# A change to a kernel

A Trainium2 kernel in Tile for eight cores. Each change is traced through the code before it is run; then its result is given, and at the end why.

## The inputs

From the reference program:

~~~python
kernel_name = 'mk_recurrent_d1_jaxref_r4_5c8bf4'
~~~

The reference program's inputs, by name, type and shape, before any split over the cores:

~~~text
L0_attn_x: bfloat16 [8, 512, 256]
L0_attn_W1q: bfloat16 [256, 256]
L0_attn_b1q: bfloat16 [256]
L0_attn_W2q: bfloat16 [256, 256]
L0_attn_b2q: bfloat16 [256]
L0_attn_W1k: bfloat16 [256, 256]
L0_attn_b1k: bfloat16 [256]
L0_attn_W2k: bfloat16 [256, 256]
L0_attn_b2k: bfloat16 [256]
L0_attn_W1v: bfloat16 [256, 256]
L0_attn_b1v: bfloat16 [256]
L0_attn_W2v: bfloat16 [256, 256]
L0_attn_b2v: bfloat16 [256]
L0_attn_ln_w: bfloat16 [256]
L0_attn_ln_b: bfloat16 [256]
L0_ffn_W1: bfloat16 [1024, 256]
L0_ffn_b1: bfloat16 [1024]
L0_ffn_W2: bfloat16 [256, 1024]
L0_ffn_b2: bfloat16 [256]
~~~

## The kernel

This version passes the check below.

~~~python
import concourse.bass as bass
from concourse import mybir
from concourse.libnrt import (
    PhysicalAddress,
    get_dma_mask_from_physical,
    logical_to_physical_core_id,
)
BF = mybir.dt.bfloat16
F32 = mybir.dt.float32
ACTF = mybir.ActivationFunctionType
ALU = mybir.AluOpType
AX = mybir.AxisListType
ENG = mybir.EngineType
P = 128
ALL = [list(range(8))]
SCALE = float(1.0 / (256.0 * 512.0) ** 0.5)
CHIP = ("core_a", "core_b", "hbm")
DIE = ("core_b", "hbm")
PIECES = [(0, 0, 128), (1, 0, 128), (2, 0, 64), (2, 64, 128), (3, 0, 64), (3, 64, 128)]
def input_shard_spec():
    return {
        "L0_attn_x": (CHIP, None, None),
        "L0_ffn_W1": (DIE, None),
        "L0_ffn_W2": (None, DIE),
        "L0_ffn_b1": (DIE,),
    }
def kernel(tc, ins, outs):
    nc = tc.nc
    out = outs[0]
    x = ins["L0_attn_x"]
    with (
        tc.sbuf_pool(name="const", bufs=1) as const,
        tc.sbuf_pool(name="work", bufs=2) as work,
        tc.psum_pool(name="ps", bufs=6) as psum,
        tc.psum_pool(name="pst", bufs=2) as psumt,
    ):
        def tile(shape, dt, name):
            return const.tile(shape, dt, name=name)
        xs = tile([P, 4, 256], BF, "xs")
        wsh = tile([P, 2, 2, 256], BF, "wsh")
        W1 = {n: tile([P, 2, 256], BF, f"w1{n}") for n in "qkv"}
        W2 = {n: tile([P, 2, 256], BF, f"w2{n}") for n in "qkv"}
        browA = tile([8, P], BF, "browA")
        browB = tile([4, P], BF, "browB")
        b2v = tile([P, 256], BF, "b2v")
        b2z = tile([P, 256], BF, "b2z")
        lnw = tile([P, 256], BF, "lnw")
        lnb = tile([P, 256], BF, "lnb")
        every = tile([5, 2], F32, "every")
        own1 = tile([P, 2, 258], BF, "own1")
        own2 = tile([P, 2, 256], BF, "own2")
        all1 = tile([P, 3, 2, 258], BF, "all1")
        all2 = tile([P, 3, 2, 256], BF, "all2")
        recv = [tile([P, 8, 256], BF, f"recv{t}") for t in range(4)]
        def row(key, r):
            return ins[key].rearrange("(k p) -> k p", p=P) if r else ins[key].rearrange("(o c) -> o c", o=1)
        def wld(key):
            return ins[key].rearrange("(k p) c -> p k c", p=P)
        nc.vector.memset(every[:], 1e-5 * 262144.0)
        with (
            tc.collective(replica_groups=ALL, shared_outs=[every[:], all1[:], all2[:]] + [r[:] for r in recv], sems=3 + len(PIECES)) as cc,
            tc.manual_schedule(engines={ENG.PE, ENG.DVE, ENG.Activation, ENG.SP, ENG.Pool}),
        ):
            def spread(parts, one):
                for arm in tc.SwitchCoreId([ENG.Pool], n=256):
                    base = arm.logical - arm.logical % 8
                    rank = arm.logical % 8
                    par = arm.node_id_4 & 1
                    mates = [rank - rank % 4 + (rank + d) % 4 for d in (1, 2, 3)]
                    phys = {r: logical_to_physical_core_id(base + r, par, trn_type="TRN2") for r in mates + [rank]}
                    pa = {r: PhysicalAddress.from_phys(phys[r], node_id=arm.node_id_4) for r in mates}
                    emask = 0xFFFF
                    for r in mates:
                        emask &= get_dma_mask_from_physical(phys[rank], phys[r])
                    for at, sem in parts:
                        if one:
                            dsts = [bass.Dst(at((rank - r) % 4), rid=pa[r].rid, pnc=pa[r].pnc, write_sem=sem.sem) for r in mates]
                            cc.remote_dma_fused([bass.RemoteDMATransfer(dma_engine_mask=emask & -emask, src=bass.Src(at(0)), dsts=dsts)])
                        else:
                            for r in mates:
                                cc.remote_dma(at((rank - r) % 4), at(0), remote_sem=sem, pid=pa[r].pnc, routing_id=pa[r].rid, dma_engine_mask=emask)
            nc.gpsimd.memset(b2z[:], 0.0)
            xr = x[0].rearrange("(t p) c -> p t c", p=P)
            nc.sync.dma_start(out=xs[:, 0:2, :], in_=xr[:, 0:2, :])
            nc.scalar.dma_start(out=xs[:, 2:4, :], in_=xr[:, 2:4, :])
            nc.sync.dma_start(out=wsh[:, 0], in_=wld("L0_ffn_W1"))
            nc.scalar.dma_start(out=wsh[:, 1], in_=wld("L0_ffn_W2"))
            nc.scalar.preload_act_table(ACTF.Gelu)
            nc.sync.dma_start(out=W1["q"][:], in_=wld("L0_attn_W1q"))
            for i, n in enumerate("qkv"):
                nc.sync.dma_start(out=browA[2 * i : 2 * i + 2, :], in_=row(f"L0_attn_b1{n}", 1))
            nc.sync.dma_start(out=W1["k"][:], in_=wld("L0_attn_W1k"))
            nc.sync.dma_start(out=browA[6:8, :], in_=row("L0_ffn_b1", 1))
            nc.sync.dma_start(out=W1["v"][:], in_=wld("L0_attn_W1v"))
            nc.sync.dma_start(out=W2["q"][:], in_=wld("L0_attn_W2q"))
            nc.sync.dma_start(out=browB[0:2, :], in_=row("L0_attn_b2q", 1))
            nc.sync.dma_start(out=W2["k"][:], in_=wld("L0_attn_W2k"))
            nc.sync.dma_start(out=browB[2:4, :], in_=row("L0_attn_b2k", 1))
            nc.sync.dma_start(out=W2["v"][:], in_=wld("L0_attn_W2v"))
            nc.sync.dma_start(out=b2v[:], in_=row("L0_attn_b2v", 0).broadcast_to([P, 256]))
            nc.sync.dma_start(out=lnw[:], in_=row("L0_attn_ln_w", 0).broadcast_to([P, 256]))
            nc.sync.dma_start(out=lnb[:], in_=row("L0_attn_ln_b", 0).broadcast_to([P, 256]))
            nc.sync.dma_start(out=b2z[0:1, :], in_=row("L0_ffn_b2", 0))
            warm = tile([P, 512], BF, "warm")
            nc.vector.memset(warm[:], 0.0)
            mhalf = tile([P, 4], F32, "mhalf")
            nc.vector.memset(mhalf[:], -0.5)
            ones = tile([P, P], F32, "ones")
            nc.vector.memset(ones[:], 1.0 / 262144.0)
            row0 = tile([P, P], BF, "row0")
            nc.gpsimd.memset(row0[:], 0.0)
            nc.gpsimd.memset(row0[0:1, :], 1.0)
            onec = tile([P, 1], F32, "onec")
            nc.vector.memset(onec[:], 1.0)
            ident = tile([P, P], BF, "ident")
            nc.gpsimd.memset(ident[:], 1.0)
            nc.gpsimd.affine_select(out=ident[:], in_=ident[:], compare_op=ALU.is_equal, fill=0.0, base=0, pattern=[[-1, P]], channel_multiplier=1)
            mask = tile([P, P], F32, "mask")
            nc.gpsimd.memset(mask[:], SCALE)
            nc.gpsimd.affine_select(out=mask[:], in_=mask[:], compare_op=ALU.is_ge, fill=0.0, base=0, pattern=[[1, P]], channel_multiplier=-1)
            def spin(n):
                for _ in range(n):
                    pw = psum.tile([P, 512], F32, name="pw", tag="ps")
                    nc.tensor.matmul(pw[:], warm[:, 0:P], warm[:], start=True, stop=True)
            st = tile([P, 4, 6], F32, "st")
            mv = tile([P, 4, 2], F32, "mv")
            ve = tile([P, 4], F32, "ve")
            rstd = tile([P, 4], F32, "rstd")
            xn = tile([P, 4, 256], BF, "xn")
            xnT = tile([P, 2, 512], BF, "xnT")
            def ln_aggr(g):
                sl = slice(2 * g, 2 * g + 2)
                for t in (2 * g, 2 * g + 1):
                    nc.vector.bn_aggr(out=mv[:, t, :], in_=st[:, t, :])
                nc.vector.tensor_scalar(out=ve[:, sl], in0=mv[:, sl, 1], scalar1=1e-5, scalar2=None, op0=ALU.add)
                nc.gpsimd.tensor_tensor(out=rstd[:, sl], in0=ve[:, sl], in1=mhalf[:, sl], op=ALU.pow)
            xnp = {}
            def ln_norm(g):
                for t in (2 * g, 2 * g + 1):
                    nc.vector.tensor_scalar(out=xn[:, t, :], in0=xs[:, t, :], scalar1=mv[:, t, 0:1], scalar2=rstd[:, t : t + 1], op0=ALU.subtract, op1=ALU.mult)
                pt = psumt.tile([P, 2, 2, P], BF, name="ptx", tag="pt")
                for t in range(2):
                    for k in range(2):
                        nc.tensor.transpose(pt[:, k, t, :], xn[:, 2 * g + t, k * P : (k + 1) * P], ident[:])
                xnp[g] = pt
            def ln_evac(g):
                nc.vector.tensor_copy(xnT[:, :, g * 256 : (g + 1) * 256], xnp[g][:].rearrange("p k t c -> p k (t c)"))
            spin(9)
            for t in (0, 1):
                nc.vector.bn_stats(out=st[:, t, :], in_=xs[:, t, :])
            ln_aggr(0)
            for t in (2, 3):
                nc.vector.bn_stats(out=st[:, t, :], in_=xs[:, t, :])
            asum = tile([P, 2], F32, "asum")
            junk = tile([P, 512], BF, "junk")
            for i in range(2):
                nc.scalar.activation(out=junk[:], in_=wsh[:, i].rearrange("p a b -> p (a b)"), func=ACTF.Abs, accum_out=asum[:, i : i + 1])
            pg = psumt.tile([1, 2], F32, name="pg", tag="pt")
            nc.tensor.matmul(pg[:], onec[:], asum[:], start=True, stop=True)
            ln_norm(0)
            ln_aggr(1)
            nc.vector.tensor_copy(every[0:1, :], pg[:])
            spread([(lambda sl: every[sl : sl + 1, :], cc.sems[0])], True)
            ln_evac(0)
            ptw = psumt.tile([P, 2, 512], BF, name="ptw", tag="pt")
            for b in range(2):
                for k in range(2):
                    nc.tensor.transpose(ptw[:, b, k * P : (k + 1) * P], wsh[:, 0, b, k * P : (k + 1) * P], ident[:])
                for k in range(2):
                    nc.tensor.transpose(ptw[:, b, 256 + k * P : 256 + (k + 1) * P], wsh[:, 1, k, b * P : (b + 1) * P], ident[:])
            wT = tile([P, 2, 512], BF, "wT")
            nc.scalar.copy(wT[:], ptw[:])
            h = {n: tile([P, 2, 512], BF, f"h{n}") for n in "qkv"}
            hp = {}
            def layer1(g, ns="qkv"):
                for n in ns:
                    for m in range(2):
                        if g == 0:
                            hp[n, m] = psum.tile([P, 512], F32, name="ps", tag="ps")
                        for k in range(2):
                            nc.tensor.matmul(hp[n, m][:, g * 256 : (g + 1) * 256], W1[n][:, k, m * P : (m + 1) * P], xnT[:, k, g * 256 : (g + 1) * 256], start=k == 0, stop=k == 1)
            layer1(0, "qk")
            ln_norm(1)
            ln_evac(1)
            layer1(0, "v")
            pbA = psumt.tile([P, 8], BF, name="pbA", tag="pt")
            nc.tensor.transpose(pbA[:], browA[:], ident[:8, :8])
            bA = tile([P, 8], F32, "bA")
            nc.vector.tensor_copy(bA[:], pbA[:])
            nc.vector.tensor_copy(own1[:, :, 256], pbA[:, 6:8])
            nc.vector.memset(own1[:, :, 257], 0.0)
            layer1(1, "q")
            pbB = psumt.tile([P, 4], BF, name="pbB", tag="pt")
            nc.tensor.transpose(pbB[:], browB[:], ident[:4, :4])
            bB = tile([P, 4], F32, "bB")
            nc.vector.tensor_copy(bB[:], pbB[:])
            cc.wait_inc(cc.sems[0], 3, acquire=[every[:]])
            pgs = psumt.tile([P, 2], F32, name="pgs", tag="pt")
            nc.tensor.matmul(pgs[:], ones[0:5, :], every[:], start=True, stop=True)
            gam = tile([P, 2], F32, "gam")
            nc.vector.reciprocal(out=gam[:], in_=pgs[:])
            for i in range(2):
                w = wT[:, :, i * 256 : (i + 1) * 256]
                nc.vector.tensor_scalar(out=w, in0=w, scalar1=gam[:, i : i + 1], scalar2=192.0, op0=ALU.mult, op1=ALU.add)
                nc.vector.tensor_scalar(out=w, in0=w, scalar1=193.0, scalar2=191.0, op0=ALU.min, op1=ALU.max)
                nc.vector.tensor_scalar(out=(own2 if i else own1)[:, :, 0:256], in0=w, scalar1=192.0, scalar2=None, op0=ALU.subtract)
            spread([(lambda sl: all1[:, sl - 1] if sl else own1[:], cc.sems[1]), (lambda sl: all2[:, sl - 1] if sl else own2[:], cc.sems[2])], False)
            layer1(1, "kv")
            for i, n in enumerate("qkv"):
                for m in range(2):
                    nc.scalar.activation(out=h[n][:, m, :], in_=hp[n, m][:], func=ACTF.Gelu, bias=bA[:, 2 * i + m : 2 * i + m + 1], scale=1.0)
            qk = {n: tile([P, 2, 512], BF, f"{n}T") for n in "qk"}
            def layer2(n, on_act):
                for m in range(2):
                    ps = psum.tile([P, 512], F32, name="ps", tag="ps")
                    for k in range(2):
                        nc.tensor.matmul(ps[:], W2[n][:, k, m * P : (m + 1) * P], h[n][:, k, :], start=k == 0, stop=k == 1)
                    b = bB[:, 2 * "qk".index(n) + m : 2 * "qk".index(n) + m + 1]
                    if m in on_act:
                        nc.scalar.activation(out=qk[n][:, m, :], in_=ps[:], func=ACTF.Identity, bias=b, scale=1.0)
                    else:
                        nc.vector.tensor_scalar(out=qk[n][:, m, :], in0=ps[:], scalar1=b, scalar2=None, op0=ALU.add)
            hf = tile([P, 8, 512], BF, "hf")
            layer2("q", ())
            pown = []
            for f in range(2):
                ps = psumt.tile([P, 512], F32, name="pown", tag="pt")
                for k in range(2):
                    nc.tensor.matmul(ps[:], own1[:, f, k * P : (k + 1) * P], xnT[:, k, :], start=k == 0, stop=k == 1)
                pown.append(ps)
            def own_relu(f):
                nc.scalar.activation(out=hf[:, f, :], in_=pown[f][:], func=ACTF.Relu, bias=own1[:, f, 256:257], scale=1.0)
            own_relu(0)
            layer2("k", (1,))
            own_relu(1)
            v = tile([P, 4, 256], BF, "v")
            for g in range(2):
                ps = psum.tile([P, 2, 256], F32, name="ps", tag="ps")
                for t in range(2):
                    tt = 2 * g + t
                    for k in range(2):
                        nc.tensor.matmul(ps[:, t, :], h["v"][:, k, tt * P : (tt + 1) * P], W2["v"][:, k, :], start=k == 0, stop=k == 1)
                nc.vector.tensor_tensor(out=v[:, 2 * g : 2 * g + 2, :], in0=ps[:], in1=b2v[:, None, :].broadcast_to([P, 2, 256]), op=ALU.add)
            sT = tile([P, 4, 512], BF, "sT")
            for j in range(4):
                w = 512 - j * P
                ps = psum.tile([P, 512], F32, name="ps", tag="ps")
                for k in range(2):
                    nc.tensor.matmul(ps[:, :w], qk["k"][:, k, j * P : (j + 1) * P], qk["q"][:, k, j * P :], start=k == 0, stop=k == 1)
                nc.vector.tensor_tensor(out=sT[:, j, j * P : (j + 1) * P], in0=ps[:, :P], in1=mask[:], op=ALU.mult)
                if w > P:
                    nc.scalar.activation(out=sT[:, j, (j + 1) * P :], in_=ps[:, P:w], func=ACTF.Copy, scale=SCALE)
            def ffn1(lo, hi, fs, on_dve=()):
                gs = slice(lo, hi)
                for f in fs:
                    w = all1[:, f // 2 - 1, f % 2]
                    ps = psum.tile([P, hi - lo], F32, name="ps", tag="ps")
                    for k in range(2):
                        nc.tensor.matmul(ps[:], w[:, k * P : (k + 1) * P], xnT[:, k, gs], start=k == 0, stop=k == 1)
                    b = w[:, 256:257]
                    if f in on_dve:
                        nc.vector.tensor_scalar(out=hf[:, f, gs], in0=ps[:], scalar1=b, scalar2=0.0, op0=ALU.add, op1=ALU.max)
                    else:
                        nc.scalar.activation(out=hf[:, f, gs], in_=ps[:], func=ACTF.Relu, bias=b, scale=1.0)
            zs = {}
            def ffn2(t):
                ps = psum.tile([P, 256], F32, name="ps", tag="ps")
                nc.tensor.matmul(ps[:], row0[:], b2z[:], start=True, stop=False)
                for f in range(8):
                    w = all2[:, f // 2 - 1, f % 2, :] if f >= 2 else own2[:, f, :]
                    nc.tensor.matmul(ps[:], hf[:, f, t * P : (t + 1) * P], w, start=False, stop=f == 7)
                zs[t] = ps
            def silu(t):
                ps = zs[t]
                zs[t] = work.tile([P, 256], BF, name="gt", tag="gt")
                nc.scalar.activation(out=zs[t][:], in_=ps[:], func=ACTF.Silu)
            def fmul(t):
                nc.vector.tensor_tensor(out=zs[t][:], in0=zs[t][:], in1=s[:, t, :], op=ALU.mult)
            def fadd(t):
                nc.vector.tensor_tensor(out=recv[t][:, 0, :], in0=zs[t][:], in1=xs[:, t, :], op=ALU.add)
            def phys_of(arm):
                base = arm.logical - arm.logical % 8
                return [logical_to_physical_core_id(base + r, arm.node_id_4 & 1, trn_type="TRN2") for r in range(8)]
            def send(arm, pieces):
                rank = arm.logical % 8
                if rank == 0:
                    return
                phys = phys_of(arm)
                pa = PhysicalAddress.from_phys(phys[0], node_id=arm.node_id_4)
                dmask = get_dma_mask_from_physical(phys[rank], phys[0])
                for t, lo, hi in pieces:
                    buf = recv[t]
                    cc.remote_dma(buf[lo:hi, rank, :], buf[lo:hi, 0, :], remote_sem=cc.sems[3 + PIECES.index((t, lo, hi))], pid=pa.pnc, routing_id=pa.rid, dma_engine_mask=dmask)
            ost = tile([P, 4, 6], F32, "ost")
            omv = tile([P, 4, 2], F32, "omv")
            ove = tile([P, 4], F32, "ove")
            orstd = tile([P, 4], F32, "orstd")
            s = tile([P, 4, 256], BF, "s")
            ops = {}
            def att(i):
                ps = (psumt if i < 2 else psum).tile([P, 256], F32, name="po", tag="pt" if i < 2 else "ps")
                ops[i] = ps
                for j in range(i + 1):
                    nc.tensor.matmul(ps[:], sT[:, j, i * P : (i + 1) * P], v[:, j, :], start=j == 0, stop=j == i)
            def obn(ts):
                for i in ts:
                    nc.vector.bn_stats(out=ost[:, i, :], in_=ops[i][:])
            def ostats(ts):
                for i in ts:
                    nc.vector.bn_aggr(out=omv[:, i, :], in_=ost[:, i, :])
                sl = slice(ts[0], ts[-1] + 1)
                nc.vector.tensor_scalar(out=ove[:, sl], in0=omv[:, sl, 1], scalar1=1e-5, scalar2=None, op0=ALU.add)
                nc.gpsimd.tensor_tensor(out=orstd[:, sl], in0=ove[:, sl], in1=mhalf[:, sl], op=ALU.pow)
                for i in ts:
                    nc.vector.scalar_tensor_tensor(out=s[:, i, :], in0=ops[i][:], scalar=omv[:, i, 0:1], in1=lnw[:], op0=ALU.subtract, op1=ALU.mult)
            def oscale(i):
                nc.vector.scalar_tensor_tensor(out=s[:, i, :], in0=s[:, i, :], scalar=orstd[:, i : i + 1], in1=lnb[:], op0=ALU.mult, op1=ALU.add)
            cc.wait_inc(cc.sems[1], 48, acquire=[all1[:]])
            ffn1(0, 256, range(2, 8), (4,))
            nc.scalar.preload_act_table(ACTF.Silu)
            for i in range(4):
                att(i)
            cc.wait_inc(cc.sems[2], 48, acquire=[all2[:]])
            ffn2(0)
            silu(0)
            obn((0, 1))
            ostats((0, 1))
            oscale(0)
            fmul(0)
            oscale(1)
            fadd(0)
            for arm in tc.SwitchCoreId([ENG.Pool], n=256):
                send(arm, PIECES[:1])
            ffn2(1)
            silu(1)
            obn((2, 3))
            fmul(1)
            ffn1(256, 512, range(2, 8))
            fadd(1)
            ostats((2, 3))
            ffn2(2)
            oscale(2)
            silu(2)
            fmul(2)
            oscale(3)
            fadd(2)
            ffn2(3)
            silu(3)
            fmul(3)
            fadd(3)
            ov = out.rearrange("b (t p) c -> t p b c", p=P)
            for arm in tc.SwitchCoreId([ENG.Pool, ENG.SP], n=256):
                send(arm, PIECES[1:])
                if arm.logical % 8 == 0:
                    inc = sum(get_dma_mask_from_physical(r, phys_of(arm)[0]).bit_count() for r in phys_of(arm)[1:])
                    for i, (t, lo, hi) in enumerate(PIECES):
                        cc.wait_inc(cc.sems[3 + i], inc, acquire=[recv[t][lo:hi]])
                        nc.sync.dma_start(out=ov[t, lo:hi], in_=recv[t][lo:hi])
~~~

## The check

Each version is built for the chip and then run in the instruction-level simulator with its race detector on. The run must end, and the outputs must be finite and agree with the reference within bounds. A version can fail by a data race, a semaphore race, a deadlock, NaN or inf, wrong values, a read of memory that it has not written, or a refusal by the build. The simulator fills memory that was never written with NaN and refuses most reads of bytes that still belong to an earlier tile. Tile gives a tile its slot at its first write; tiles of one tag take their slots in the order in which the code first writes them, while other ready work may be reordered; a deadlock over slots is found when the kernel is built. The race detector takes semaphore waits and drains, with what follows from them, as order. Queue order serves between TensorE's matmuls and transposes, except in the row-tile case below; on another engine it does not order a compute instruction's write after an earlier compute instruction's read, whatever the distance. It also counts as data races, when nothing orders them, two engines on one PSUM bank and 32-partition quadrant, reads included; two matmuls from different row tiles of one tiling mode into one bank and quadrant; and two Pool instructions in which different Q7 cores both read or both write the same 16 partitions, the cores being counted from each operand's start partition. A wait on an engine's compute instruction covers its earlier compute instructions. Most reads of SBUF or PSUM bytes last written under another tensor's name are refused, padding included.

## Change 1, to the kernel above

~~~diff
--- before.py
+++ after.py
@@ -31,8 +31,7 @@
     with (
         tc.sbuf_pool(name="const", bufs=1) as const,
         tc.sbuf_pool(name="work", bufs=2) as work,
-        tc.psum_pool(name="ps", bufs=6) as psum,
-        tc.psum_pool(name="pst", bufs=2) as psumt,
+        tc.psum_pool(name="ps", bufs=8) as psum,
     ):
         def tile(shape, dt, name):
             return const.tile(shape, dt, name=name)
@@ -40,8 +39,8 @@
         wsh = tile([P, 2, 2, 256], BF, "wsh")
         W1 = {n: tile([P, 2, 256], BF, f"w1{n}") for n in "qkv"}
         W2 = {n: tile([P, 2, 256], BF, f"w2{n}") for n in "qkv"}
-        browA = tile([8, P], BF, "browA")
-        browB = tile([4, P], BF, "browB")
+        b1 = tile([P, 6], BF, "b1")
+        b2 = tile([P, 4], BF, "b2")
         b2v = tile([P, 256], BF, "b2v")
         b2z = tile([P, 256], BF, "b2z")
         lnw = tile([P, 256], BF, "lnw")
@@ -52,8 +51,10 @@
         all1 = tile([P, 3, 2, 258], BF, "all1")
         all2 = tile([P, 3, 2, 256], BF, "all2")
         recv = [tile([P, 8, 256], BF, f"recv{t}") for t in range(4)]
-        def row(key, r):
-            return ins[key].rearrange("(k p) -> k p", p=P) if r else ins[key].rearrange("(o c) -> o c", o=1)
+        def row(key):
+            return ins[key].rearrange("(o c) -> o c", o=1)
+        def col(key):
+            return ins[key].rearrange("(k p) -> p k", p=P)
         def wld(key):
             return ins[key].rearrange("(k p) c -> p k c", p=P)
         nc.vector.memset(every[:], 1e-5 * 262144.0)
@@ -86,21 +87,18 @@
             nc.sync.dma_start(out=wsh[:, 0], in_=wld("L0_ffn_W1"))
             nc.scalar.dma_start(out=wsh[:, 1], in_=wld("L0_ffn_W2"))
             nc.scalar.preload_act_table(ACTF.Gelu)
-            nc.sync.dma_start(out=W1["q"][:], in_=wld("L0_attn_W1q"))
             for i, n in enumerate("qkv"):
-                nc.sync.dma_start(out=browA[2 * i : 2 * i + 2, :], in_=row(f"L0_attn_b1{n}", 1))
-            nc.sync.dma_start(out=W1["k"][:], in_=wld("L0_attn_W1k"))
-            nc.sync.dma_start(out=browA[6:8, :], in_=row("L0_ffn_b1", 1))
-            nc.sync.dma_start(out=W1["v"][:], in_=wld("L0_attn_W1v"))
-            nc.sync.dma_start(out=W2["q"][:], in_=wld("L0_attn_W2q"))
-            nc.sync.dma_start(out=browB[0:2, :], in_=row("L0_attn_b2q", 1))
-            nc.sync.dma_start(out=W2["k"][:], in_=wld("L0_attn_W2k"))
-            nc.sync.dma_start(out=browB[2:4, :], in_=row("L0_attn_b2k", 1))
+                nc.sync.dma_start(out=W1[n][:], in_=wld(f"L0_attn_W1{n}"))
+                nc.sync.dma_start(out=b1[:, 2 * i : 2 * i + 2], in_=col(f"L0_attn_b1{n}"))
+            nc.sync.dma_start(out=own1[:, :, 256], in_=col("L0_ffn_b1"))
+            for i, n in enumerate("qk"):
+                nc.sync.dma_start(out=W2[n][:], in_=wld(f"L0_attn_W2{n}"))
+                nc.sync.dma_start(out=b2[:, 2 * i : 2 * i + 2], in_=col(f"L0_attn_b2{n}"))
             nc.sync.dma_start(out=W2["v"][:], in_=wld("L0_attn_W2v"))
-            nc.sync.dma_start(out=b2v[:], in_=row("L0_attn_b2v", 0).broadcast_to([P, 256]))
-            nc.sync.dma_start(out=lnw[:], in_=row("L0_attn_ln_w", 0).broadcast_to([P, 256]))
-            nc.sync.dma_start(out=lnb[:], in_=row("L0_attn_ln_b", 0).broadcast_to([P, 256]))
-            nc.sync.dma_start(out=b2z[0:1, :], in_=row("L0_ffn_b2", 0))
+            nc.sync.dma_start(out=b2v[:], in_=row("L0_attn_b2v").broadcast_to([P, 256]))
+            nc.sync.dma_start(out=lnw[:], in_=row("L0_attn_ln_w").broadcast_to([P, 256]))
+            nc.sync.dma_start(out=lnb[:], in_=row("L0_attn_ln_b").broadcast_to([P, 256]))
+            nc.sync.dma_start(out=b2z[0:1, :], in_=row("L0_ffn_b2"))
             warm = tile([P, 512], BF, "warm")
             nc.vector.memset(warm[:], 0.0)
             mhalf = tile([P, 4], F32, "mhalf")
@@ -112,6 +110,7 @@
             nc.gpsimd.memset(row0[0:1, :], 1.0)
             onec = tile([P, 1], F32, "onec")
             nc.vector.memset(onec[:], 1.0)
+            nc.vector.memset(own1[:, :, 257], 0.0)
             ident = tile([P, P], BF, "ident")
             nc.gpsimd.memset(ident[:], 1.0)
             nc.gpsimd.affine_select(out=ident[:], in_=ident[:], compare_op=ALU.is_equal, fill=0.0, base=0, pattern=[[-1, P]], channel_multiplier=1)
@@ -129,110 +128,105 @@
             xn = tile([P, 4, 256], BF, "xn")
             xnT = tile([P, 2, 512], BF, "xnT")
             def ln_aggr(g):
-                sl = slice(2 * g, 2 * g + 2)
                 for t in (2 * g, 2 * g + 1):
                     nc.vector.bn_aggr(out=mv[:, t, :], in_=st[:, t, :])
-                nc.vector.tensor_scalar(out=ve[:, sl], in0=mv[:, sl, 1], scalar1=1e-5, scalar2=None, op0=ALU.add)
+            def ln_rstd(g, eng):
+                sl = slice(2 * g, 2 * g + 2)
+                eng.tensor_scalar(out=ve[:, sl], in0=mv[:, sl, 1], scalar1=1e-5, scalar2=None, op0=ALU.add)
                 nc.gpsimd.tensor_tensor(out=rstd[:, sl], in0=ve[:, sl], in1=mhalf[:, sl], op=ALU.pow)
             xnp = {}
-            def ln_norm(g):
-                for t in (2 * g, 2 * g + 1):
-                    nc.vector.tensor_scalar(out=xn[:, t, :], in0=xs[:, t, :], scalar1=mv[:, t, 0:1], scalar2=rstd[:, t : t + 1], op0=ALU.subtract, op1=ALU.mult)
-                pt = psumt.tile([P, 2, 2, P], BF, name="ptx", tag="pt")
-                for t in range(2):
-                    for k in range(2):
-                        nc.tensor.transpose(pt[:, k, t, :], xn[:, 2 * g + t, k * P : (k + 1) * P], ident[:])
-                xnp[g] = pt
-            def ln_evac(g):
-                nc.vector.tensor_copy(xnT[:, :, g * 256 : (g + 1) * 256], xnp[g][:].rearrange("p k t c -> p k (t c)"))
-            spin(9)
-            for t in (0, 1):
-                nc.vector.bn_stats(out=st[:, t, :], in_=xs[:, t, :])
-            ln_aggr(0)
-            for t in (2, 3):
-                nc.vector.bn_stats(out=st[:, t, :], in_=xs[:, t, :])
+            def ln_norm(t):
+                nc.vector.tensor_scalar(out=xn[:, t, :], in0=xs[:, t, :], scalar1=mv[:, t, 0:1], scalar2=rstd[:, t : t + 1], op0=ALU.subtract, op1=ALU.mult)
+            def ln_tr(t):
+                xnp[t] = psum.tile([P, 2, P], BF, name="ptx", tag="ps")
+                for k in range(2):
+                    nc.tensor.transpose(xnp[t][:, k, :], xn[:, t, k * P : (k + 1) * P], ident[:])
+            def ln_evac(t):
+                nc.vector.tensor_copy(xnT[:, :, t * P : (t + 1) * P], xnp[t][:])
+            spin(7)
+            ptw = psum.tile([P, 2, 512], BF, name="ptw", tag="ps")
+            for b in range(2):
+                for k in range(2):
+                    nc.tensor.transpose(ptw[:, b, k * P : (k + 1) * P], wsh[:, 0, b, k * P : (k + 1) * P], ident[:])
+            for b in range(2):
+                for k in range(2):
+                    nc.tensor.transpose(ptw[:, b, 256 + k * P : 256 + (k + 1) * P], wsh[:, 1, k, b * P : (b + 1) * P], ident[:])
             asum = tile([P, 2], F32, "asum")
             junk = tile([P, 512], BF, "junk")
             for i in range(2):
                 nc.scalar.activation(out=junk[:], in_=wsh[:, i].rearrange("p a b -> p (a b)"), func=ACTF.Abs, accum_out=asum[:, i : i + 1])
-            pg = psumt.tile([1, 2], F32, name="pg", tag="pt")
+            wT = tile([P, 2, 512], BF, "wT")
+            nc.scalar.copy(wT[:], ptw[:])
+            for t in range(2):
+                nc.vector.bn_stats(out=st[:, t, :], in_=xs[:, t, :])
+            ln_aggr(0)
+            ln_rstd(0, nc.vector)
+            for t in range(2, 4):
+                nc.vector.bn_stats(out=st[:, t, :], in_=xs[:, t, :])
+            ln_aggr(1)
+            ln_rstd(1, nc.gpsimd)
+            for t in range(2):
+                ln_norm(t)
+                ln_tr(t)
+            for t in range(2):
+                ln_evac(t)
+            pg = psum.tile([1, 2], F32, name="pg", tag="ps")
             nc.tensor.matmul(pg[:], onec[:], asum[:], start=True, stop=True)
-            ln_norm(0)
-            ln_aggr(1)
             nc.vector.tensor_copy(every[0:1, :], pg[:])
             spread([(lambda sl: every[sl : sl + 1, :], cc.sems[0])], True)
-            ln_evac(0)
-            ptw = psumt.tile([P, 2, 512], BF, name="ptw", tag="pt")
-            for b in range(2):
-                for k in range(2):
-                    nc.tensor.transpose(ptw[:, b, k * P : (k + 1) * P], wsh[:, 0, b, k * P : (k + 1) * P], ident[:])
-                for k in range(2):
-                    nc.tensor.transpose(ptw[:, b, 256 + k * P : 256 + (k + 1) * P], wsh[:, 1, k, b * P : (b + 1) * P], ident[:])
-            wT = tile([P, 2, 512], BF, "wT")
-            nc.scalar.copy(wT[:], ptw[:])
             h = {n: tile([P, 2, 512], BF, f"h{n}") for n in "qkv"}
             hp = {}
-            def layer1(g, ns="qkv"):
-                for n in ns:
-                    for m in range(2):
-                        if g == 0:
-                            hp[n, m] = psum.tile([P, 512], F32, name="ps", tag="ps")
-                        for k in range(2):
-                            nc.tensor.matmul(hp[n, m][:, g * 256 : (g + 1) * 256], W1[n][:, k, m * P : (m + 1) * P], xnT[:, k, g * 256 : (g + 1) * 256], start=k == 0, stop=k == 1)
-            layer1(0, "qk")
-            ln_norm(1)
-            ln_evac(1)
-            layer1(0, "v")
-            pbA = psumt.tile([P, 8], BF, name="pbA", tag="pt")
-            nc.tensor.transpose(pbA[:], browA[:], ident[:8, :8])
-            bA = tile([P, 8], F32, "bA")
-            nc.vector.tensor_copy(bA[:], pbA[:])
-            nc.vector.tensor_copy(own1[:, :, 256], pbA[:, 6:8])
-            nc.vector.memset(own1[:, :, 257], 0.0)
-            layer1(1, "q")
-            pbB = psumt.tile([P, 4], BF, name="pbB", tag="pt")
-            nc.tensor.transpose(pbB[:], browB[:], ident[:4, :4])
-            bB = tile([P, 4], F32, "bB")
-            nc.vector.tensor_copy(bB[:], pbB[:])
+            def layer1(n, m, lo, hi):
+                if lo == 0:
+                    hp[n, m] = psum.tile([P, 512], F32, name="ps", tag="ps")
+                for k in range(2):
+                    nc.tensor.matmul(hp[n, m][:, lo:hi], W1[n][:, k, m * P : (m + 1) * P], xnT[:, k, lo:hi], start=k == 0, stop=k == 1)
+            def gelu(n, m, lo, hi):
+                c = 2 * "qkv".index(n) + m
+                nc.scalar.activation(out=h[n][:, m, lo:hi], in_=hp[n, m][:, lo:hi], func=ACTF.Gelu, bias=b1[:, c : c + 1], scale=1.0)
+            for n in "qk":
+                for m in range(2):
+                    layer1(n, m, 0, 256)
+                    gelu(n, m, 0, 256)
+            for t in range(2, 4):
+                ln_norm(t)
+                ln_tr(t)
+            for t in range(2, 4):
+                ln_evac(t)
+            for n in "qk":
+                for m in range(2):
+                    layer1(n, m, 256, 512)
+                    gelu(n, m, 256, 512)
+            for m in range(2):
+                layer1("v", m, 0, 512)
+                gelu("v", m, 0, 512)
             cc.wait_inc(cc.sems[0], 3, acquire=[every[:]])
-            pgs = psumt.tile([P, 2], F32, name="pgs", tag="pt")
+            pgs = psum.tile([P, 2], F32, name="pgs", tag="ps")
             nc.tensor.matmul(pgs[:], ones[0:5, :], every[:], start=True, stop=True)
             gam = tile([P, 2], F32, "gam")
             nc.vector.reciprocal(out=gam[:], in_=pgs[:])
-            for i in range(2):
+            def quant(i):
                 w = wT[:, :, i * 256 : (i + 1) * 256]
                 nc.vector.tensor_scalar(out=w, in0=w, scalar1=gam[:, i : i + 1], scalar2=192.0, op0=ALU.mult, op1=ALU.add)
                 nc.vector.tensor_scalar(out=w, in0=w, scalar1=193.0, scalar2=191.0, op0=ALU.min, op1=ALU.max)
                 nc.vector.tensor_scalar(out=(own2 if i else own1)[:, :, 0:256], in0=w, scalar1=192.0, scalar2=None, op0=ALU.subtract)
+            quant(0)
             spread([(lambda sl: all1[:, sl - 1] if sl else own1[:], cc.sems[1]), (lambda sl: all2[:, sl - 1] if sl else own2[:], cc.sems[2])], False)
-            layer1(1, "kv")
-            for i, n in enumerate("qkv"):
-                for m in range(2):
-                    nc.scalar.activation(out=h[n][:, m, :], in_=hp[n, m][:], func=ACTF.Gelu, bias=bA[:, 2 * i + m : 2 * i + m + 1], scale=1.0)
             qk = {n: tile([P, 2, 512], BF, f"{n}T") for n in "qk"}
             def layer2(n, on_act):
                 for m in range(2):
                     ps = psum.tile([P, 512], F32, name="ps", tag="ps")
                     for k in range(2):
                         nc.tensor.matmul(ps[:], W2[n][:, k, m * P : (m + 1) * P], h[n][:, k, :], start=k == 0, stop=k == 1)
-                    b = bB[:, 2 * "qk".index(n) + m : 2 * "qk".index(n) + m + 1]
+                    c = 2 * "qk".index(n) + m
                     if m in on_act:
-                        nc.scalar.activation(out=qk[n][:, m, :], in_=ps[:], func=ACTF.Identity, bias=b, scale=1.0)
+                        nc.scalar.activation(out=qk[n][:, m, :], in_=ps[:], func=ACTF.Identity, bias=b2[:, c : c + 1], scale=1.0)
                     else:
-                        nc.vector.tensor_scalar(out=qk[n][:, m, :], in0=ps[:], scalar1=b, scalar2=None, op0=ALU.add)
+                        nc.vector.tensor_scalar(out=qk[n][:, m, :], in0=ps[:], scalar1=b2[:, c : c + 1], scalar2=None, op0=ALU.add)
             hf = tile([P, 8, 512], BF, "hf")
             layer2("q", ())
-            pown = []
-            for f in range(2):
-                ps = psumt.tile([P, 512], F32, name="pown", tag="pt")
-                for k in range(2):
-                    nc.tensor.matmul(ps[:], own1[:, f, k * P : (k + 1) * P], xnT[:, k, :], start=k == 0, stop=k == 1)
-                pown.append(ps)
-            def own_relu(f):
-                nc.scalar.activation(out=hf[:, f, :], in_=pown[f][:], func=ACTF.Relu, bias=own1[:, f, 256:257], scale=1.0)
-            own_relu(0)
-            layer2("k", (1,))
-            own_relu(1)
+            layer2("k", (0, 1))
+            quant(1)
             v = tile([P, 4, 256], BF, "v")
             for g in range(2):
                 ps = psum.tile([P, 2, 256], F32, name="ps", tag="ps")
@@ -241,6 +235,11 @@
                     for k in range(2):
                         nc.tensor.matmul(ps[:, t, :], h["v"][:, k, tt * P : (tt + 1) * P], W2["v"][:, k, :], start=k == 0, stop=k == 1)
                 nc.vector.tensor_tensor(out=v[:, 2 * g : 2 * g + 2, :], in0=ps[:], in1=b2v[:, None, :].broadcast_to([P, 2, 256]), op=ALU.add)
+            for f in range(2):
+                ps = psum.tile([P, 512], F32, name="ps", tag="ps")
+                for k in range(2):
+                    nc.tensor.matmul(ps[:], own1[:, f, k * P : (k + 1) * P], xnT[:, k, :], start=k == 0, stop=k == 1)
+                nc.scalar.activation(out=hf[:, f, :], in_=ps[:], func=ACTF.Relu, bias=own1[:, f, 256:257], scale=1.0)
             sT = tile([P, 4, 512], BF, "sT")
             for j in range(4):
                 w = 512 - j * P
@@ -298,7 +297,7 @@
             s = tile([P, 4, 256], BF, "s")
             ops = {}
             def att(i):
-                ps = (psumt if i < 2 else psum).tile([P, 256], F32, name="po", tag="pt" if i < 2 else "ps")
+                ps = psum.tile([P, 256], F32, name="po", tag="ps")
                 ops[i] = ps
                 for j in range(i + 1):
                     nc.tensor.matmul(ps[:], sT[:, j, i * P : (i + 1) * P], v[:, j, :], start=j == 0, stop=j == i)
@@ -315,17 +314,19 @@
                     nc.vector.scalar_tensor_tensor(out=s[:, i, :], in0=ops[i][:], scalar=omv[:, i, 0:1], in1=lnw[:], op0=ALU.subtract, op1=ALU.mult)
             def oscale(i):
                 nc.vector.scalar_tensor_tensor(out=s[:, i, :], in0=s[:, i, :], scalar=orstd[:, i : i + 1], in1=lnb[:], op0=ALU.mult, op1=ALU.add)
+            nc.scalar.preload_act_table(ACTF.Silu)
+            att(0)
+            att(1)
+            obn((0, 1))
             cc.wait_inc(cc.sems[1], 48, acquire=[all1[:]])
-            ffn1(0, 256, range(2, 8), (4,))
-            nc.scalar.preload_act_table(ACTF.Silu)
-            for i in range(4):
-                att(i)
+            ffn1(0, 256, range(2, 8), (3, 5))
+            ostats((0, 1))
+            att(2)
+            obn((2,))
             cc.wait_inc(cc.sems[2], 48, acquire=[all2[:]])
             ffn2(0)
+            oscale(0)
             silu(0)
-            obn((0, 1))
-            ostats((0, 1))
-            oscale(0)
             fmul(0)
             oscale(1)
             fadd(0)
@@ -333,17 +334,19 @@
                 send(arm, PIECES[:1])
             ffn2(1)
             silu(1)
-            obn((2, 3))
             fmul(1)
-            ffn1(256, 512, range(2, 8))
+            ffn1(256, 384, range(2, 8), (2, 4, 6))
             fadd(1)
+            att(3)
+            obn((3,))
             ostats((2, 3))
             ffn2(2)
             oscale(2)
             silu(2)
             fmul(2)
+            ffn1(384, 512, range(2, 8), (2, 4, 6))
+            fadd(2)
             oscale(3)
-            fadd(2)
             ffn2(3)
             silu(3)
             fmul(3)
~~~

### Trace

1. The hunks in order.
 - Pools: `psumt` goes. One PSUM pool "ps" has `bufs=8`, and every PSUM tile now has tag "ps".
 - `browA`/`browB` [8,P]/[4,P] become `b1` [P,6] and `b2` [P,4], both bf16. `row` is split into `row` and `col`.
 - Loads: biases arrive by column DMA. `own1[:, :, 256]` is written by a DMA from `L0_ffn_b1`.
 - `memset(own1[:, :, 257], 0.0)` moves up.
 - Layer norm is split per 128 rows. `ln_rstd(1, nc.gpsimd)` puts one add on Pool. `spin` drops from 9 to 7. `ptw` and `wT` move earlier.
 - `layer1` takes (n, m, lo, hi), and `gelu` works on halves.
 - The quantisation loop becomes `quant(i)`: `quant(0)` stands before the second `spread`, `quant(1)` after `layer2("k", (0, 1))`.
 - `pown` moves after v and uses pool "ps".
 - `att` uses the single pool. The tail is reordered: `att(0)`, `att(1)` come before `wait_inc(cc.sems[1], 48`, `ffn1` runs on 256, 128 and 128 columns, and `att(3)` comes late.

2. Are eight slots legal and enough at the start? PSUM has 8 banks per partition, and each tile is at most 2 KiB: `ptw` [P,2,512] bf16 is exactly 2048 B, `hp` [P,512] fp32 is 2048 B. The seven `pw` take seven slots and nothing reads them. `ptw` is the eighth. Then come ptx0, ptx1, pg, hp q0, q1, k0, k1, ptx2, ptx3, hp v0, v1, pgs. From q0 on, the long-lived tiles are the four hp of q and k, held until their second gelu. With ptx2, ptx3, v0, v1 that makes eight. pgs needs one more slot, and ptx2 is freed by `ln_evac(2)`, which depends on nothing later. No cycle there.

3. Does the half gelu disturb the other half of the bank? `gelu(n, m, 0, 256)` reads columns 0..255 on ScalarE; `layer1(n, m, 256, 512)` then writes 256..511 with `start=k == 0`. The Trainium skill's PSUM page says first_mm clears bits over the whole bank but not data. Columns 0..255 are already finished, so their sums survive. The bank sharing between PE and ACT is one tensor, whose same-bank pairs Tile serialises. This holds.

4. New biases. `b1[:, c : c + 1]` with c = 0..5 is written by three DMAs: q 0:2, k 2:4, v 4:6. The source `(k p) -> p k` with p=128 gives [128,2], which matches. `b2` gets columns 0:2 and 2:4, with c = 0..3. A bf16 [P,1] scalar is allowed on VectorE by the vector engine page. On ScalarE, `own1[:, f, 256:257]` was already a bf16 bias. The element-wise DMA is slow but writes the named bytes. Column 257 of `own1` is memset, and 0:256 come from `quant(0)`. All 258 columns of `own1` are therefore written before `spread` reads `own1[:]`.

5. The Pool add in `ln_rstd(1, nc.gpsimd)`: `ve` and `mv` are SBUF fp32, 128 partitions from 0, no PSUM operand. The following `pow` reads `ve` on the same cores' partitions, and Tile follows that dependence. Legal.

6. What does the second `spread` read, and who has written it by then? The lines in program order:
 `quant(0)`
 `spread([(lambda sl: all1[:, sl - 1] if sl else own1[:], cc.sems[1]), (lambda sl: all2[:, sl - 1] if sl else own2[:], cc.sems[2])], False)`
 and, after both `layer2` calls, `quant(1)`.
 Running `spread` by hand with `one` False: part 0 has at(0) = `own1[:]`, three `cc.remote_dma` to mates into `all1` slots (rank - r) % 4 - 1. Part 1 has at(0) = `own2[:]`, three `cc.remote_dma` into `all2`.
 Writers of `own2`: only `(own2 if i else own1)[:, :, 0:256]` with i = 1, thus `quant(1)`. No memset and no DMA names `own2`. In the old code the loop `for i in range(2)` completed both writes before `spread`.

7. Can a reorder bring `quant(1)` ahead of the send? Tile records dependences as instructions are traced. The send of `own2[:]` is traced with no earlier writer, so it gets no RAW edge. `quant(1)` is traced after it and becomes a write after a read: it must wait for the send. The order forced is thus the wrong one: the three sends of `own2` come first and read 128 × 2 × 256 bf16 elements that nothing has written. Moreover, Tile gives `own2` its slot only at its first write, which stands in `quant(1)`, so the read is of a tile that has no bytes of its own yet. This applies on each core, and the `lambda` does not defer anything: `at(0)` is evaluated inside `spread` while it is traced.

8. What would follow if the read were let through? `all2` on the mates would hold unwritten bytes, NaN in the simulator. `wait_inc(cc.sems[2], 48, acquire=[all2[:]])` would pass, and `ffn2(0)` would multiply `hf` for f = 2..7 with NaN. The NaN would come well after the unwritten read.

9. Remaining places. Tail slots: ops0 and ops1 are held until `ostats((0, 1))`, which follows `ffn1(0, 256, ...)`; six slots serve its six tiles, each released by one ACT or DVE read. Those DVE reads (f = 3, 5) precede `ostats` in the code, so no cycle arises. `att(2)` is held until `ostats((2, 3))`; ffn2 tiles 0 and 1, the six tiles of `ffn1(256, 384)` and att(3) pass through the others. `ffn2(2)` needs `hf` columns 256..383, written by `ffn1(256, 384)`; `ffn2(3)` needs 384..511, written before it. `fmul(3)` follows `oscale(3)`. `pown` reads `own1` after `quant(0)`, and f < 2 in `ffn2` uses `own2` after `quant(1)`. These hold.

10. Weighing. The one fault found is the send of `own2` before its only writer, certain on every schedule because the dependence runs the wrong way. The first symptom should be the refused read of never-written memory, whether it is met when the tile without a slot is read or in simulation. NaN (E) is its consequence and so ranks second; a build refusal (H) over the unallocated tile is a smaller possibility. The forecast is a failure by a read of unwritten memory.

Verdict before the run: it reads memory that it has not written, or goes out of bounds (chance of passing: 3 in 100).

### Result

The version read memory that it had not written, or went out of bounds.

~~~text
concourse.bass_interp.WorkerFailure: Worker process crashed during simulation: 5 (exit code 1), 6 (exit code 1), 7 (exit code 1), 8 (exit code 1)
Worker 5 raised RuntimeError: Attempt to read data for sbuf tensor own2_119 (id: 22) accessed memory that's uninitialized
(The other workers' errors are in this exception's `raised`, and on stderr.)
~~~

## Trying a fix

Steps 6 and 7 found this fault. Worker 5's `own2_119` (id 22) is the `own2` tile, sent as `own2[:]` by the second `spread` before `quant(1)`, its only writer. Workers 6, 7 and 8 crashed too, likely on the same read.

~~~diff
--- before.py
+++ after.py
@@ -212,5 +212,5 @@
                 nc.vector.tensor_scalar(out=(own2 if i else own1)[:, :, 0:256], in0=w, scalar1=192.0, scalar2=None, op0=ALU.subtract)
             quant(0)
-            spread([(lambda sl: all1[:, sl - 1] if sl else own1[:], cc.sems[1]), (lambda sl: all2[:, sl - 1] if sl else own2[:], cc.sems[2])], False)
+            spread([(lambda sl: all1[:, sl - 1] if sl else own1[:], cc.sems[1])], False)
             qk = {n: tile([P, 2, 512], BF, f"{n}T") for n in "qk"}
             def layer2(n, on_act):
@@ -228,4 +228,5 @@
             layer2("k", (0, 1))
             quant(1)
+            spread([(lambda sl: all2[:, sl - 1] if sl else own2[:], cc.sems[2])], False)
             v = tile([P, 4, 256], BF, "v")
             for g in range(2):
~~~

Each send now follows its writer, so the three reads of `own2[:]` wait for `quant(1)`, which stays deferred. Each part keeps its semaphore and three sends, so both totals stay 48. The added switch holds only Pool; `quant(1)` needs nothing that Pool does later, so no cycle arises. The first run stopped before the reordered tail, where a hidden race could remain. That is the main doubt; a pass is likely. Chance of passing: 88 in 100.

The patched version passed the check.

The run confirms that sending `own2[:]` after `quant(1)` cures the fault; the patched version was not run on a chip. It keeps the deferred `quant(1)` and the early send of `own1`, and gives up the shared switch for the two sends, adding one on Pool. Moving `quant(1)` ahead of the old `spread` would also put writer before send, but give up the deferral. What workers 6, 7 and 8 read was a guess.

## Why change 1 failed

The code shows the rule: a read that the program writes before any write has no producer to wait for, so Tile can only order the later write after it. Before the change, `for i in range(2)` filled both sources ahead of the `spread`, which protected these lines.

A chip would be harmed too, by the order of the code: the mates would receive whatever bytes lay in `own2`'s place, and `ffn2` would multiply by them (not run).

The trace in hindsight. The forecast was right. Step 6 decided it by listing every writer of `own2`, and step 7 fixed the direction of the dependence.

Step 2 has a false count. It says "With ptx2, ptx3, v0, v1 that makes eight. pgs needs one more slot, and ptx2 is freed by `ln_evac(2)`". By the time the v tiles are written, ptx2 and ptx3 have had to be evacuated, since `layer1("v", m, 0, 512)` also reads the `xnT` columns filled from them. Of the tiles that it counts, the four of q and k, v0, v1 and pgs make at most seven live. The conclusion of no cycle stands.

The simulation was reached, so step 10's build refusal did not occur. Nor does the message bear out step 7's "a tile that has no bytes of its own yet": it reports an uninitialized read of a tensor under `own2`'s own name. The patched version passed, so the reordered tail hid no second fault that the check finds.

To carry over. When a change moves a send or a write of its source, list the writers of each source, and check that every byte sent has been written before the send in program order.
